# A change to a kernel

A Trainium2 kernel in raw Bass. Each change is traced through the code before it is run; then its result is given, and at the end why.

## The inputs

The reference program's inputs, by name, type and shape:

~~~text
x: float32 [50000, 64]
src: int32 [50000]
dst: int32 [50000]
edge_type_16: int32 [50000]
L0_gnn_weight: float32 [16, 64, 64]
L1_gnn_weight: float32 [8, 64, 64]
L1_gnn_w_comp: float32 [16, 8]
L1_gnn_h_bias: float32 [64]
L1_gnn_loop_weight: float32 [64, 64]
~~~

## The kernel

This version passes the check below. Parts that the changes do not touch are left out, as marked.

~~~python
from contextlib import ExitStack
import numpy as np
import concourse.bass as bass
from concourse import mybir
P = 128
D = 64
T = 4
RING = 4
A, B = 4, 4
WIN = 4
WINDOWS = ((0, 2), (40, 3), (80, WIN))
CUTS = tuple(n // RING for n, _ in WINDOWS[1:])
SHOWS_FROM = (6, 20, 10, 20)
SHOW_CUTS = tuple(sorted({*SHOWS_FROM, *CUTS}))
NG = 8
# ... lines 16 to 18 left out
AX = mybir.AxisListType
F32 = mybir.dt.float32
BF16 = mybir.dt.bfloat16
I32 = mybir.dt.int32
# ... lines 23 to 26 left out
class Step:
    def __init__(self, turn, u, total, past=0, least=None):
        self.fixed = isinstance(turn, int)
        self.turn, self.u, self.total, self.past = turn + u // RING, u % RING, total, past
        self.least = (turn if self.fixed else least) + u // RING
    def back(self, lag):
        return Step(self.turn, self.u - lag, self.total, self.past, self.least)
    @property
    def live(self):
        return not self.fixed or 0 <= RING * self.turn + self.u < self.total
    @property
    def n(self):
        return self.turn * RING + self.u
    def had(self, n):
        return not self.fixed or RING * self.turn + self.u >= n
    def count(self, each=1, ago=0):
        return (self.turn * RING + self.past * self.total + (self.u + 1 - ago)) * each
# ... lines 44 to 49 stand in the diff
def shows(s):
    return s.live and s.least >= SHOWS_FROM[s.u]
# ... lines 52 to 55 left out
def pipeline(eng, total, lags, step, past=0, head=1, cuts=()):
    end = total // RING
    written = -(-lags // RING)
    for s in range(RING * head):
        step(Step(s // RING, s % RING, total, past))
    first = head
    for cut in (*cuts, end):
        if cut > first:
            with eng.Fori(first, cut) as turn:
                for u in range(RING):
                    step(Step(turn, u, total, past, first))
        if cut < end:
            for n in range(RING * cut, RING * (cut + written)):
                step(Step(n // RING, n % RING, total, past))
        first = cut + written
    for s in range(RING * end, total + lags):
        step(Step(s // RING, s % RING, total, past))
def two_layer_rgcn(nc, x, src_cols, dst_rows, dst_cols, type_rows, type_cols, W0, V1, comp1, bias1, loop1, out):
    N = x.shape[0]
    R = W0.shape[0]
    NB = V1.shape[0]
    NT = padded_tiles(N)
    NF = N // P
    NR = N - NF * P
    ET = dst_cols.shape[1]
    QUADS = ET // T
    GROUPS = NT // NG
    TPP = dst_rows.shape[1] // P
# ... lines 84 to 89 stand in the diff
        def sb(name, shape, dt=F32):
            return ctx.enter_context(nc.sbuf_tensor(name, shape, dt))
        def psum(name, shape):
            return ctx.enter_context(nc.psum_tensor(name, shape, F32))
        def sem(name):
            return ctx.enter_context(nc.semaphore(name))
        mask_dram = nc.dram_tensor("mask_dram", [A, ET * P], BF16).ap()
# ... lines 97 to 103 stand in the diff
        row = sb("row", [P, 1])
# ... lines 105 to 124 stand in the diff
        type_a = sb("type_a", [P, EP], I32)
        mask_r = sb("mask_r", [P, A, EP], BF16)
        type_c = sb("type_c", [P, ET], I32)
        type_b = sb("type_b", [P, ET], I32)
        is_b = sb("is_b", [P, ET, B], U8)
        w0 = sb("w0", [P, 2, B, D])
        w1 = sb("w1", [P, 2 * B, D])
        wt = sb("wt", [P, 2 * B, D])
        v1 = sb("v1", [P, NB, D])
        comp = sb("comp", [P, 2 * B, NB])
        loopw = sb("loopw", [P, 2, D])
        bias = sb("bias", [P, D])
        bias_rest = sb("bias_rest", [P, D])
        bias_parts = sb("bias_parts", [P, NG, D], BF16)
        part_rows = sb("part_rows", [P, P], BF16)
        reach = sb("reach", [1, ET], I32)
        passes1 = sb("passes1", [P, 1], I32)
        idx = sb("idx", [P, RING, T], I32)
# ... lines 143 to 150 stand in the diff
        std = sb("std", [P, RING, NG])
        rstd = sb("rstd", [P, RING, NG])
        total = sb("total", [P, 2, T])
# ... lines 154 to 160 left out
        rest = sb("rest", [P, 2, T, D])
        low = sb("low", [P, 2, T, D], BF16)
# ... lines 163 to 172 stand in the diff
        ps_w = [psum(f"ps_w{i}", [P, 2, WC]) for i in range(2)]
        w0_in = sem("w0_in")
        const_in = sem("const_in")
# ... lines 176 to 184 stand in the diff
        mask_out = sem("mask_out")
        ready = sem("ready")
        class Layer:
            def __init__(s, n):
# ... lines 189 to 209 left out
                s.added = sem(f"added{n}")
                s.start = sem(f"start{n}")
# ... lines 212 to 218 stand in the diff
                s.win_lag = s.turn_lag + 3
                s.add_lag = s.turn_lag + 4
                s.head = 2
        layers = [Layer(0), Layer(1)]
        held = {name: sem(f"held_{name}") for name in ("pool", "sp", "dve")}
# ... lines 224 to 244 left out
        reach_made = sem("reach_made")
        quads_by_window = [n for n, _ in WINDOWS] + [QUADS]
        MOVES = 2 * len(WINDOWS)
        edge_tiles_by_window = [(T * n, T * quads_by_window[i + 1], w) for i, (n, w) in enumerate(WINDOWS)]
        acc_tiles = acc[:].rearrange("p (t d) -> p t d", d=D)
# ... lines 250 to 253 left out
        lowest = [NG * shown_before(q) for q in quads]
        REACHES = len(set(lowest))
# ... lines 256 to 263 stand in the diff
            return s.turn * (RING // 2) + (s.u // 2 + 1)
# ... lines 265 to 272 stand in the diff
        def place_uses(w):
# ... lines 274 to 305 stand in the diff
                    for u in range(RING):
                        sp.wait_ge(m_x1_out[u], 16 * ((GROUPS - u + RING - 1) // RING))
# ... lines 308 to 316 left out
                        sp.sem_inc(held["sp"], 1)
                    sp.dma_start(dense[:, w.u], x1_dram[:, bass.ds(shown_before(w) * (NG * D), NG * D)]
                                 ).then_inc(f_x1_in[w.u], 16)
            def show_stores(w):
                if shows(w):
                    sp.wait_ge(f_sum, shown_before(w) + (1 + w.past * SHOWN))
                    sp.sem_inc(held["sp"], 1)
# ... lines 324 to 337 stand in the diff
                            sp.wait_ge(L.masked_done, m.count(ago=RING))
                            sp.sem_inc(held["sp"], 1)
                        for p in range(2):
                            for a2 in range(2):
                                sp.dma_start(
                                    mask[a2 * D:a2 * D + D, m.u, p],
                                    mask_dram[2 * p + a2, bass.ds(m.n * (T * P), T * P)].unsqueeze(0)
                                    .broadcast_to([D, T * P])).then_inc(L.mask_in[m.u], 16)
# ... lines 346 to 375 stand in the diff
                b = s.back(3)
                if b.live:
# ... lines 378 to 382 left out
                        sp.sem_inc(held["sp"], 1)
                    sp.dma_start(x1_dram[:, columns], acc[:, columns]).then_inc(m_x1_out[b.u], 16)
                    sp.wait_ge(m_h[b.u % 2], halves(b))
                    sp.sem_inc(held["sp"], 1)
# ... lines 387 to 404 stand in the diff
            nc.gpsimd.memset(bias_parts[:], 0.0).then_inc(bias_made, 1)
            nc.gpsimd.memset(part_rows[:], 0.0).then_inc(bias_made, 1)
# ... lines 407 to 431 stand in the diff
                        pool.wait_ge(m_h[n % 2], (n - RING) // 2 + 1)
# ... lines 433 to 438 left out
                if h >= 0 and h % 2:
# ... lines 440 to 445 left out
                    nc.gpsimd.tensor_tensor(shown[:, r].rearrange("p (t d) -> p t d", d=D), tiles,
                                            rstd[:, r].unsqueeze(2).broadcast_to([P, NG, D]),
                                            ALU.mult).then_inc(m_h[1], 1)
            for n in range(GROUPS + 3):
# ... lines 450 to 460 stand in the diff
                        pe.wait_ge(L.masked_done, s.count(ago=2))
# ... lines 462 to 490 left out
                def step(s):
                    turned, made_, won = s.back(L.turn_lag), s.back(L.prod_lag), s.back(L.win_lag)
                    if turned.live:
                        turn_rows(turned)
                    if made_.live:
# ... lines 496 to 505 stand in the diff
            pe.wait_ge(bias_made, 8)
            def mid(s):
# ... lines 508 to 516 left out
                if b.live:
# ... lines 518 to 522 left out
                    for j in range(NG // 2):
                        mm = pe.matmul(loops(b)[:, j], hT_sb[:, b.u, j * P:j * P + P],
# ... lines 525 to 530 stand in the diff
            w_split = W0.rearrange("(p a b) d o -> a d p b o", p=2, a=2)
            v_split = V1.rearrange("c d o -> d c o")
            comp_split = comp1.rearrange("(p a b) c -> a p b c", p=2, a=2)
# ... lines 534 to 540 stand in the diff
                    act.dma_start(comp[half_p, p * B:p * B + B],
                                  comp_split[a2, p].unsqueeze(0).broadcast_to([D, B, NB])).then_inc(const_in, 16)
# ... lines 543 to 554 stand in the diff
                            act.wait_ge(L.rows_in[s.u][t // 2], s.uses(8 * T))
# ... lines 556 to 608 left out
                def step(s):
                    if s.back(L.pick_lag).live:
                        first(s.back(L.pick_lag))
                        if layer == 1:
                            far(s.back(L.pick_lag))
                            one_hot(s.back(L.pick_lag))
                    if layer == 1 and s.live:
                        double(s)
                    if layer == 0 and s.live:
                        total_rows(s)
                        negate(s)
                    if layer == 0 and s.back(1).live:
                        normalize(s.back(1))
# ... lines 622 to 632 stand in the diff
                if q.live:
# ... lines 634 to 667 left out
        def _(dve):
            steps = [0]
            def done(ins):
# ... lines 671 to 706 stand in the diff
                    if s.had(2):
                        dve.wait_ge(L.twice_done, s.count(ago=2))
# ... lines 709 to 743 left out
                def one_hot(s, t):
# ... lines 745 to 747 left out
                    if t % 2:
                        dve.wait_ge(L.chosen, s.count(each=B - 1) - (1 - t // 2) - 1)
                    nodes = window(s) * P
                    h = dve.tensor_scalar(hot[:, i, t, 0:nodes], iota[:, 0:nodes], rel[:, bass.ds(s.n * T + t, 1)],
# ... lines 752 to 775 stand in the diff
                    to = acc[:, bass.ds(at, columns)]
                    dve.tensor_tensor(to, ps_w[t // 2][:, t % 2, 0:columns], to, ALU.add).then_inc(L.added, 1)
                def show(w):
                    dve.wait_ge(L.added, w.count(each=T))
                    dve.wait_ge(f_x1_in[w.u], (place_uses(w) + 1) * 16)
# ... lines 781 to 790 stand in the diff
                    if layer == 1 and shows(s.back(L.add_lag)):
                        show(s.back(L.add_lag))
                    if lm:
                        if layer == 0:
                            one_hot(picked, 0)
                            one_hot(picked, 1)
                        choose(picked, 2)
# ... lines 798 to 815 stand in the diff
                    if lw:
                        add_window(won, 1, at[1])
                    if ln:
                        invert(s)
                    if lw:
                        add_window(won, 2, at[2])
                    if lt:
                        mask_rows(turned, 0)
                    if lw:
                        add_window(won, 3, at[3])
                    if ln:
# ... lines 827 to 886 stand in the diff
                q, h = s.back(3), s.back(4)
# ... lines 888 to 907 left out
                if h.live and h.u % 2 == 0:
# ... lines 909 to 912 left out
                    dve.tensor_tensor(shown[:, h.u].rearrange("p (t d) -> p t d", d=D), dense_tiles(h),
                                      rstd[:, h.u].unsqueeze(2).broadcast_to([P, NG, D]), ALU.mult).then_inc(m_h[0], 1)
            pipeline(dve, GROUPS, 4, mid, head=2)
# ... lines 916 to 921 stand in the diff
                columns = slice((SHOWN + j) * NG * D, (SHOWN + j + 1) * NG * D)
                dve.scalar_tensor_tensor(x1, acc[:, columns], 0.0, x1, ALU.max, ALU.add).then_inc(l_sum, 1)
# ... lines 924 to 928 left out
    src, dst, kind = (np.asarray(v).astype(np.int32) for v in (src, dst, edge_type_16))
# ... lines 930 to 948 left out
~~~

## The check

Each version is built for the chip and then run in the instruction-level simulator with its race detector on. The run must end, and the outputs must be finite and agree with the reference within bounds. A version can fail by a data race, a semaphore race, a deadlock, NaN or inf, wrong values, a read of memory that it has not written, or a refusal by the build. The simulator fills memory that was never written with NaN and refuses most reads of bytes that still belong to an earlier tile.

## Change 1, to the kernel above

~~~diff
--- before.py
+++ after.py
@@ -44,6 +44,9 @@
     def uses(self, each, ago=0):
         per_pass = (self.total - self.u + RING - 1) // RING
         return (self.turn + self.past * per_pass + (1 - ago)) * each
+    def copies(self, each):
+        per_pass = (self.total - self.u - 1) // RING
+        return (self.turn + self.past * per_pass) * each
 def window(s):
     n = RING * s.least + s.u
     return next(w for first, w in reversed(WINDOWS) if n >= first)
@@ -84,6 +87,7 @@
     EP = type_rows.shape[1]
     WC = WIN * D
     LAST = (NT - 1) * D
+    DUMP = (NT + WIN - 1) * D
     assert R == A * B and A == 4 and ET % T == 0 and D * 2 == P
     assert QUADS * T == NT and NF // T == QUADS - 1 and NF % T and NR
     with ExitStack() as ctx:
@@ -97,7 +101,7 @@
         span_dram = nc.dram_tensor("span_dram", [2, ET], I32).ap()
         x1_dram = nc.dram_tensor("x1_dram", [P, NT * D], F32).ap()
         h1_dram = nc.dram_tensor("h1_dram", [P * NT, D], F32).ap()
-        acc = sb("acc", [P, (NT + WIN - 1) * D])
+        acc = sb("acc", [P, DUMP + WC])
         iota_i = sb("iota_i", [P, WIN * P], I32)
         iota = sb("iota", [P, WIN * P], I16)
         row_i = sb("row_i", [P, 1], I32)
@@ -105,20 +109,22 @@
         ident = sb("ident", [P, P])
         eps = sb("eps", [P, 1])
         one = sb("one", [P, 1])
-        zero = sb("zero", [P, 1])
         src_i = sb("src_i", [P, ET], I32)
         src_h = sb("src_h", [P, ET], I32)
         dst_i = sb("dst_i", [P, ET], I32)
         low_i = sb("low_i", [P, ET], I32)
-        low_f = sb("low_f", [P, ET])
         rel0 = sb("rel0", [P, ET])
         rel = sb("rel", [P, ET])
         drow = sb("drow", [ET // TPP, TPP, P], I32)
         lohi = sb("lohi", [ET // TPP, 2, TPP], I32)
         span = sb("span", [P, 2, ET], I32)
-        wide = sb("wide", [P, ET], I32)
         widest = sb("widest", [P, 1], I32)
         passes = sb("passes", [P, 1], I32)
+        passes0 = sb("passes0", [P, 1], I32)
+        early = sb("early", [P, 1], I32)
+        early_f = sb("early_f", [P, 1])
+        dump = sb("dump", [1, 2], I32)
+        next_off = sb("next_off", [1, QUADS, T], I32)
         off0 = sb("off0", [1, QUADS, T], I32)
         off = sb("off", [1, QUADS, T], I32)
         type_r = sb("type_r", [P, EP], I32)
@@ -143,8 +149,7 @@
         mask = sb("mask", [P, RING, 2, T * P], BF16)
         sel = sb("sel", [P, RING, T, B], U8)
         rows = sb("rows", [P, RING, T, D])
-        x_part = sb("x_part", [P, RING, T, D])
-        first_pass = sb("first_pass", [P, 1])
+        spare = sb("spare", [P, 2, NG * D])
         sums = sb("sums", [P, RING, NG])
         mean = sb("mean", [P, RING, NG])
         spread = sb("spread", [P, RING, NG])
@@ -163,10 +168,13 @@
         hot = sb("hot", [P, 2, T, WIN * P], BF16)
         dense = sb("dense", [P, RING, NG * D])
         shown = sb("shown", [P, RING, NG * D])
+        low_f = dense[:, 0, 0:ET]
+        wide = dense[:, 1, 0:ET].bitcast(I32)
+        ahead = dense[:, 2, 0:ET].bitcast(I32)
         square_of_x1 = rows[:].rearrange("p (i r) t d -> p i (r t d)", i=2)
         hT_sb = masked[:].rearrange("p i q e -> p (i q) e")
         last_x1 = [shown[:, r] for r in range(RING)]
-        last_x1 += [x_part[:, 2 * r:2 * r + 2].rearrange("p i t d -> p (i t d)") for r in range(2)]
+        last_x1 += [spare[:, r] for r in range(2)]
         last_x1 += [w0[:].rearrange("k p b o -> k (p b o)")]
         ps_t = [psum(f"ps_t{i}", [P, T * P]) for i in range(2)]
         ps_y = [psum(f"ps_y{i}", [P, T, B, D]) for i in range(2)]
@@ -176,9 +184,17 @@
         bias_made = sem("bias_made")
         edges_in = sem("edges_in")
         src_in = sem("src_in")
-        acc_zero = sem("acc_zero")
-        zero_made = sem("zero_made")
+        tail_zero = sem("tail_zero")
         made = sem("made")
+        types_in = sem("types_in")
+        drow_in = sem("drow_in")
+        mask_made = sem("mask_made")
+        lohi_made = sem("lohi_made")
+        ident_made = sem("ident_made")
+        is_b_made = sem("is_b_made")
+        ahead_made = sem("ahead_made")
+        src_h_made = sem("src_h_made")
+        w1_made = sem("w1_made")
         c_dve = sem("c_dve")
         span_out = sem("span_out")
         span_in = sem("span_in")
@@ -212,7 +228,6 @@
                 s.moved = sem(f"moved{n}")
                 s.x_in = [sem(f"x_in{n}{i}") for i in range(RING)]
                 s.x_tail = sem(f"x_tail{n}")
-                s.x_added = sem(f"x_added{n}")
                 s.turn_lag = (2, 1)[n]
                 s.prod_lag = s.turn_lag + 1
                 s.pick_lag = s.turn_lag + 2
@@ -256,8 +271,8 @@
         HT_LAG, ACC_LAG = 4, 6
         SHOW_LOAD_LAG, SHOW_STORE_LAG = 6, 9
         LAST_STORES = len(last_x1) + 1
-        X_LAG = 4
-        HALF_ACC = NT // 2 * D
+        X_AHEAD = 2
+        LOADED = QUADS - 1 - X_AHEAD
         def dense_tiles(s):
             return dense[:, s.u].rearrange("p (t d) -> p t d", d=D)
         def halves(s):
@@ -265,8 +280,9 @@
         def loops(s):
             return ps_y[s.u % 2][:, 0:2].rearrange("n t b o -> n (t b o)").rearrange("n (j m) -> n j m", m=2 * D)
         def load_passes(eng, kind, layer):
-            count = passes1 if layer else passes
-            return nc.values_load(count[0:1, 0:1], engines=[kind], min_val=1, max_val=-(-NT // WINDOWS[0][1]) + layer,
+            eng.wait_ge(ready, 1)
+            count = passes1 if layer else passes0
+            return nc.values_load(count[0:1, 0:1], engines=[kind], min_val=1, max_val=-(-NT // WINDOWS[0][1]) + 1,
                                   skip_runtime_bounds_check_because="a span of node tiles over WIN")
         def high(words):
             return words.bitcast(BF16).rearrange("... (d two) -> ... d two", two=2)[..., 1]
@@ -274,32 +290,39 @@
             return w.turn - SHOWS_FROM[w.u] + w.past * shown_by_place[w.u]
         def group_dram(table, n):
             return table[bass.ds(n * (NG * P), NG * P), :].rearrange("(t p) d -> p t d", p=P)
-        def pass_start(eng, L, k):
-            eng.wait_ge(L.start, k + 1)
+        def layer_passes(eng, kind, layer, passing):
+            L = layers[layer]
+            if layer == 0:
+                passing(0)
+            with eng.Fori(1 - layer, load_passes(eng, kind, layer)) as k:
+                eng.wait_ge(L.start, k + layer)
+                passing(k)
         block = ctx.enter_context(nc.Block())
         @block.sync
         def _(sp):
-            sp.dma_start(drow[:], dst_rows.rearrange("q (t e) -> q t e", e=P)).then_inc(edges_in, 16)
-            sp.dma_start(type_r[:], type_rows).then_inc(edges_in, 16)
+            sp.dma_start(src_i[:], src_cols).then_inc(src_in, 16)
+            sp.dma_start(type_r[:], type_rows).then_inc(types_in, 16)
+            sp.dma_start(drow[:], dst_rows.rearrange("q (t e) -> q t e", e=P)).then_inc(drow_in, 16)
+            sp.dma_start(type_c[:], type_cols).then_inc(edges_in, 16)
             sp.dma_start(dst_i[:], dst_cols).then_inc(edges_in, 16)
-            sp.dma_start(type_c[:], type_cols).then_inc(edges_in, 16)
-            sp.dma_start(src_i[:], src_cols).then_inc(src_in, 16)
-            sp.wait_ge(c_dve, 4)
+            sp.wait_ge(mask_made, A)
+            sp.dma_start(mask_dram.rearrange("a (q e) -> q a e", e=EP), mask_r[:]).then_inc(mask_out, 16)
+            sp.wait_ge(lohi_made, 4)
             sp.dma_start(span_dram.rearrange("h (q t) -> q h t", t=TPP), lohi[:]).then_inc(span_out, 16)
             sp.wait_ge(span_out, 16)
             sp.dma_start(span[0:1], span_dram.unsqueeze(0)).then_inc(span_in, 16)
             sp.dma_start(low_i[:], span_dram[0].unsqueeze(0).broadcast_to([P, ET])).then_inc(span_in, 16)
-            sp.wait_ge(c_dve, 9)
-            sp.dma_start(mask_dram.rearrange("a (q e) -> q a e", e=EP), mask_r[:]).then_inc(mask_out, 16)
             sp.wait_ge(mask_out, 16)
             def x_load(L, s):
+                first = s.n * (T * D)
                 if not s.fixed or s.n < NF // T:
-                    sp.dma_start(x_part[:, s.u],
+                    sp.dma_start(acc[:, bass.ds(first, T * D)].rearrange("p (t d) -> p t d", d=D),
                                  x[bass.ds(s.n * (T * P), T * P), :].rearrange("(t p) d -> p t d", p=P)).then_inc(L.x_in[s.u], 16)
                 else:
-                    sp.dma_start(x_part[:, s.u, 0:NF % T],
+                    sp.wait_ge(tail_zero, 1)
+                    sp.dma_start(acc_tiles[:, s.n * T:NF],
                                  x[s.n * T * P:NF * P, :].rearrange("(t p) d -> p t d", p=P)).then_inc(L.x_in[s.u], 16)
-                    sp.dma_start(x_part[0:NR, s.u, NF % T], x[NF * P:N, :]).then_inc(L.x_tail, 16)
+                    sp.dma_start(acc_tiles[0:NR, NF], x[NF * P:N, :]).then_inc(L.x_tail, 16)
             def last_loads(s):
                 first = RING * SHOWS_FROM[0]
                 if s.fixed and s.n == first:
@@ -324,14 +347,13 @@
                     tiles = dense[:, w.u].rearrange("p (t d) -> p t d", d=D)
                     sp.dma_start(group_dram(out, shown_before(w)), tiles).then_inc(f_out[w.u], 16)
             def edge_loads(L, layer, index):
-                passes_r = load_passes(sp, mybir.EngineType.SP, layer)
-                def step(s):
+                def step(s, x_too):
                     if s.live:
                         if s.had(RING):
                             for h in range(2):
                                 sp.wait_ge(L.rows_in[s.u][h], s.uses(8 * T, ago=1))
                                 sp.sem_inc(held["sp"], 1)
-                        sp.dma_start(idx[:, s.u], index[:, bass.ds(s.n * T, T)]).then_inc(L.idx_in[s.u], 16)
+                            sp.dma_start(idx[:, s.u], index[:, bass.ds(s.n * T, T)]).then_inc(L.idx_in[s.u], 16)
                     m = s.back(L.turn_lag)
                     if m.live:
                         if m.had(RING):
@@ -346,30 +368,29 @@
                     if layer == 1:
                         last_loads(s)
                         show_loads(s.back(SHOW_LOAD_LAG))
-                    if layer == 0 and m.live:
-                        if m.had(RING):
-                            sp.wait_ge(L.x_added, m.count(ago=RING))
-                            sp.sem_inc(held["sp"], 1)
+                    if x_too and m.live:
                         x_load(L, m)
                     c = s.back(L.turn_lag + 1)
                     if c.live:
+                        if c.fixed and c.n == 0 and layer == 0:
+                            sp.wait_ge(is_b_made, B)
                         if c.had(RING):
                             sp.wait_ge(L.chosen, c.count(each=B - 1, ago=RING))
                             sp.sem_inc(held["sp"], 1)
                         sp.dma_start(sel[:, c.u], is_b[:, bass.ds(c.n * T, T)]).then_inc(L.sel_in[c.u], 16)
                     if layer == 1:
                         show_stores(s.back(SHOW_STORE_LAG))
-                with sp.Fori(0, passes_r) as k:
-                    pass_start(sp, L, k)
-                    pipeline(sp, QUADS, SHOW_STORE_LAG if layer else L.turn_lag + 1, step, k, head=L.head,
-                             cuts=SHOW_CUTS if layer else ())
+                def passing(k):
+                    x_too = layer == 0 and isinstance(k, int)
+                    pipeline(sp, QUADS, SHOW_STORE_LAG if layer else L.turn_lag + 1, lambda s: step(s, x_too), k,
+                             head=L.head, cuts=SHOW_CUTS if layer else ())
                     if layer == 1:
                         for u in range(RING):
                             sp.wait_ge(f_out[u], (k + 1) * (16 * shown_by_place[u]))
                             sp.sem_inc(held["sp"], 1)
                         sp.wait_ge(l_x1_in, (k + 1) * (16 * len(last_x1)))
                         sp.sem_inc(held["sp"], 1)
-            sp.wait_ge(ready, 1)
+                layer_passes(sp, mybir.EngineType.SP, layer, passing)
             sp.wait_ge(src_in, 16)
             edge_loads(layers[0], 0, src_i)
             def mid(s):
@@ -387,18 +408,22 @@
                     sp.dma_start(h1_columns[:, columns], shown[:, b.u]).then_inc(m_h_out[b.u], 16)
             h1_columns = h1_dram.rearrange("(p t) d -> p (t d)", p=P)
             pipeline(sp, GROUPS, 3, mid, head=2)
+            sp.wait_ge(src_h_made, 4)
             edge_loads(layers[1], 1, src_h)
             sp.wait_ge(l_out, 16 * LAST_STORES)
         @block.gpsimd
         def _(pool):
             nc.gpsimd.memset(loopw[:], 0.0).then_inc(made, 1)
-            nc.gpsimd.memset(zero[:], 0.0).then_inc(zero_made, 1)
             nc.gpsimd.iota(iota_i[:], pattern=[[1, WIN * P]], base=0, channel_multiplier=0).then_inc(made, 1)
             nc.gpsimd.iota(row_i[:], pattern=[[0, 1]], base=0, channel_multiplier=1).then_inc(made, 1)
             nc.gpsimd.memset(eps[:], EPS).then_inc(made, 1)
             nc.gpsimd.memset(one[:], 1.0).then_inc(made, 1)
-            nc.gpsimd.memset(first_pass[:], 1.0).then_inc(made, 1)
-            nc.gpsimd.memset(acc[:, 0:HALF_ACC], 0.0).then_inc(acc_zero, 1)
+            nc.gpsimd.memset(acc[:, NF * D:DUMP + WC], 0.0).then_inc(tail_zero, 1)
+            for i, (n0, w) in enumerate(WINDOWS):
+                n1 = min(quads_by_window[i + 1], LOADED)
+                nc.gpsimd.iota(ahead[:, n0 * T:n1 * T].rearrange("p (q t) -> p q t", t=T), pattern=[[T, n1 - n0], [0, T]],
+                               base=T * (n0 + 1 + X_AHEAD) - w, channel_multiplier=0).then_inc(ahead_made, 1)
+            nc.gpsimd.memset(ahead[:, LOADED * T:], NT).then_inc(ahead_made, 1)
             starts = [n for n in range(QUADS) if n == 0 or lowest[n] != lowest[n - 1]] + [QUADS]
             for n0, n1 in zip(starts, starts[1:]):
                 nc.gpsimd.memset(reach[:, n0 * T:n1 * T], lowest[n0]).then_inc(reach_made, 1)
@@ -407,25 +432,26 @@
             pool.wait_ge(bias_made, 2)
             for r in range(0, 3 * D // 2, D // 2):
                 nc.gpsimd.memset(part_rows[r:r + 1], 1.0).then_inc(bias_made, 1)
-            def gathers(L, layer, table):
-                passes_r = load_passes(pool, mybir.EngineType.Pool, layer)
+            def gathers(L, layer, table, index):
                 def gather(s):
                     if not s.live:
                         return
-                    pool.wait_ge(L.idx_in[s.u], s.uses(16))
+                    direct = s.fixed and s.n < RING
+                    if not direct:
+                        pool.wait_ge(L.idx_in[s.u], s.copies(16))
                     if s.had(RING):
                         pool.wait_ge(L.twice_done, s.count(ago=RING))
                     pool.sem_inc(held["pool"], 1)
                     for t in range(T):
+                        at = index[:, s.n * T + t:s.n * T + t + 1] if direct else idx[:, s.u, t:t + 1]
                         nc.gpsimd.indirect_dma_start(
                             out=rows[:, s.u, t], out_offset=None, in_=table,
-                            in_offset=bass.IndirectOffsetOnAxis(ap=idx[:, s.u, t:t + 1], axis=0),
+                            in_offset=bass.IndirectOffsetOnAxis(ap=at, axis=0),
                         ).then_inc(L.rows_in[s.u][t // 2], 16)
-                with pool.Fori(0, passes_r) as k:
-                    pass_start(pool, L, k)
-                    pipeline(pool, QUADS, 0, gather, k, head=2)
-            pool.wait_ge(ready, 1)
-            gathers(layers[0], 0, x)
+                layer_passes(pool, mybir.EngineType.Pool, layer,
+                             lambda k: pipeline(pool, QUADS, 0, gather, k, head=2))
+            pool.wait_ge(src_in, 16)
+            gathers(layers[0], 0, x, src_i)
             def mid(n):
                 if n < GROUPS:
                     if n >= RING:
@@ -450,11 +476,11 @@
                 mid(n)
             for u in range(RING):
                 pool.wait_ge(m_h_out[u], 16 * ((GROUPS - u + RING - 1) // RING))
-            gathers(layers[1], 1, h1_dram)
+            pool.wait_ge(src_h_made, 4)
+            gathers(layers[1], 1, h1_dram, src_h)
         @block.tensor
         def _(pe):
             def edge_products(L, weights, layer):
-                passes_r = load_passes(pe, mybir.EngineType.PE, layer)
                 def turn_rows(s):
                     pe.wait_ge(L.twice_done, s.count())
                     if s.had(2):
@@ -496,10 +522,9 @@
                         products(made_)
                     if won.live:
                         windows(won)
-                with pe.Fori(0, passes_r) as k:
-                    pass_start(pe, L, k)
-                    pipeline(pe, QUADS, L.win_lag, step, k, head=L.head, cuts=CUTS)
-            pe.wait_ge(ready, 1)
+                layer_passes(pe, mybir.EngineType.PE, layer,
+                             lambda k: pipeline(pe, QUADS, L.win_lag, step, k, head=L.head, cuts=CUTS))
+            pe.wait_ge(ident_made, 1)
             pe.wait_ge(w0_in, 16 * 4)
             edge_products(layers[0], lambda p: w0[:, p].rearrange("k b o -> k (b o)"), 0)
             pe.wait_ge(const_in, 16 * 9)
@@ -525,6 +550,7 @@
                                        loopw[:].rearrange("k a o -> k (a o)"), start=False, stop=j == NG // 2 - 1)
                     mm.then_inc(m_loop, 1)
             pipeline(pe, GROUPS, 4, mid, head=2)
+            pe.wait_ge(w1_made, 2 * NB - 1)
             edge_products(layers[1], lambda p: w1[:, p * B:p * B + B].rearrange("k b o -> k (b o)"), 1)
         @block.scalar
         def _(act):
@@ -534,7 +560,7 @@
             for a2 in range(2):
                 for p in range(2):
                     act.dma_start(w0[a2 * D:a2 * D + D, p], w_split[a2, :, p]).then_inc(w0_in, 16)
-            act.wait_ge(made, 6)
+            act.wait_ge(made, 5)
             for a2 in range(2):
                 half_p = slice(a2 * D, a2 * D + D)
                 for p in range(2):
@@ -543,12 +569,7 @@
                 act.dma_start(v1[half_p], v_split).then_inc(const_in, 16)
                 act.dma_start(loopw[half_p, a2], loop1).then_inc(const_in, 16)
             act.dma_start(bias[:], bias1.unsqueeze(0).broadcast_to([P, D])).then_inc(const_in, 16)
-            act.wait_ge(zero_made, 1)
-            rest_acc = acc[:, HALF_ACC:]
-            act.activation(rest_acc, zero[:, 0:1].broadcast_to([P, rest_acc.shape[1]]), ACT.Copy).then_inc(acc_zero, 1)
-            act.wait_ge(ready, 1)
             def edge_scalars(L, layer):
-                passes_r = load_passes(act, mybir.EngineType.Activation, layer)
                 def total_rows(s):
                     for t in range(T):
                         if t % 2 == 0:
@@ -622,11 +643,11 @@
                     if layer == 0 and s.live:
                         square(s)
                         deviation(s)
-                with act.Fori(0, passes_r) as k:
-                    pass_start(act, L, k)
+                def passing(k):
                     if layer == 1:
                         act.wait_ge(L.moved, (k + 1) * MOVES)
                     pipeline(act, QUADS, L.pick_lag, step, k, head=L.head, cuts=CUTS)
+                layer_passes(act, mybir.EngineType.Activation, layer, passing)
             edge_scalars(layers[0], 0)
             def mid(s):
                 q = s.back(1)
@@ -671,36 +692,87 @@
                 steps[0] += 1
                 ins.then_inc(c_dve, 1)
                 dve.wait_ge(c_dve, steps[0])
-            dve.wait_ge(edges_in, 16 * 4)
-            dve.wait_ge(src_in, 16)
-            done(dve.tensor_reduce(lohi[:, 0], drow[:], AX.X, ALU.min))
-            done(dve.tensor_scalar(lohi[:, 0], lohi[:, 0], P.bit_length() - 1, None, ALU.arith_shift_right))
-            done(dve.tensor_reduce(lohi[:, 1], drow[:], AX.X, ALU.max))
-            done(dve.tensor_scalar(lohi[:, 1], lohi[:, 1], P.bit_length() - 1, None, ALU.arith_shift_right))
+            dve.wait_ge(made, 5)
+            done(dve.tensor_copy(iota[:], iota_i[:]))
+            done(dve.tensor_copy(row[:], row_i[:]))
+            dve.tensor_scalar(ident[:], iota[:, 0:P], row[:, 0:1], None, ALU.is_equal).then_inc(ident_made, 1)
+            dve.wait_ge(types_in, 16)
             done(dve.tensor_scalar(type_a[:], type_r[:], B.bit_length() - 1, None, ALU.arith_shift_right))
             for a in range(A):
-                done(dve.tensor_scalar(mask_r[:, a], type_a[:], float(a), None, ALU.is_equal))
+                dve.tensor_scalar(mask_r[:, a], type_a[:], float(a), None, ALU.is_equal).then_inc(mask_made, 1)
+            dve.wait_ge(drow_in, 16)
+            for h, op in enumerate((ALU.min, ALU.max)):
+                dve.tensor_reduce(lohi[:, h], drow[:], AX.X, op).then_inc(lohi_made, 1)
+                dve.wait_ge(lohi_made, 2 * h + 1)
+                dve.tensor_scalar(lohi[:, h], lohi[:, h], P.bit_length() - 1, None,
+                                  ALU.arith_shift_right).then_inc(lohi_made, 1)
+            dve.wait_ge(edges_in, 32)
             done(dve.tensor_scalar(type_b[:], type_c[:], B - 1, None, ALU.bitwise_and))
             for b in range(B):
-                done(dve.tensor_scalar(is_b[:, :, b], type_b[:], float(b), None, ALU.is_equal))
-            dve.wait_ge(made, 6)
-            done(dve.tensor_copy(iota[:], iota_i[:]))
-            done(dve.tensor_copy(row[:], row_i[:]))
-            done(dve.tensor_scalar(ident[:], iota[:, 0:P], row[:, 0:1], None, ALU.is_equal))
-            dve.wait_ge(span_in, 32)
-            done(dve.tensor_tensor(wide[0:1], span[0:1, 1], span[0:1, 0], ALU.subtract))
-            for e0, e1, w in edge_tiles_by_window:
-                part = wide[0:1, e0:e1]
-                by, bits = {2: (1, 1), 3: (171, 9), 4: (1, 2)}[w]
-                assert all(by * n >> bits == n // w for n in range(NT))
-                done(dve.tensor_scalar(part, part, by, None, ALU.mult))
-                done(dve.tensor_scalar(part, part, bits, None, ALU.arith_shift_right))
-            done(dve.tensor_reduce(widest[0:1], wide[0:1], AX.X, ALU.max))
-            done(dve.tensor_scalar(passes[0:1], widest[0:1], 1, None, ALU.add))
-            dve.nop().then_inc(layers[0].start, 1)
-            dve.nop().then_inc(ready, 1)
+                dve.tensor_scalar(is_b[:, :, b], type_b[:], float(b), None, ALU.is_equal).then_inc(is_b_made, 1)
+            def make_places():
+                dve.wait_ge(span_in, 32)
+                done(dve.tensor_copy(low_f[:], low_i[:]))
+                done(dve.tensor_copy(rel[:], dst_i[:]))
+                done(dve.scalar_tensor_tensor(rel[:], low_f[:], float(-P), rel[:], ALU.mult, ALU.add))
+                by_quad = span[0:1, 0].rearrange("p (q t) -> p q t", t=T)
+                done(dve.tensor_scalar(off[:], by_quad, D, None, ALU.mult))
+                for e0, e1, w in edge_tiles_by_window:
+                    done(dve.tensor_scalar(rel0[:, e0:e1], rel[:, e0:e1], float(w * P), None, ALU.add))
+                    done(dve.tensor_scalar(off0[:, e0 // T:e1 // T], off[:, e0 // T:e1 // T], w * D, None, ALU.subtract))
+            def find_early():
+                dve.wait_ge(ahead_made, len(WINDOWS) + 1)
+                done(dve.tensor_tensor(wide[:], low_i[:], ahead[:], ALU.subtract))
+                done(dve.tensor_reduce(widest[:], wide[:], AX.X, ALU.max))
+                done(dve.tensor_scalar(early[:], widest[:], 1, None, ALU.is_ge))
+                done(dve.tensor_scalar(early_f[:], early[:], float(2 * WIN * P), None, ALU.mult))
+                done(dve.scalar_tensor_tensor(rel[:], rel[:], early_f[:, 0:1], rel0[:], ALU.add, ALU.min))
+                done(dve.tensor_scalar(dump[:, 0:1], early[0:1], DUMP, None, ALU.mult))
+                done(dve.tensor_scalar(dump[:, 1:2], early[0:1], -2 * WIN * D, None, ALU.mult))
+                here, after, below = (places[:].rearrange("p q t -> p (q t)") for places in (off, next_off, off0))
+                done(dve.tensor_tensor(after, here, dump[:, 1:2].broadcast_to([1, ET]), ALU.add))
+                done(dve.tensor_tensor(after, after, below, ALU.max))
+                done(dve.tensor_tensor(here, here, dump[:, 0:1].broadcast_to([1, ET]), ALU.max))
+            def make_sources():
+                dve.wait_ge(src_in, 16)
+                dve.tensor_scalar(wide[:], src_i[:], P - 1, None, ALU.bitwise_and).then_inc(src_h_made, 1)
+                dve.wait_ge(src_h_made, 1)
+                dve.tensor_scalar(wide[:], wide[:], NT, None, ALU.mult).then_inc(src_h_made, 1)
+                dve.tensor_scalar(src_h[:], src_i[:], P.bit_length() - 1, None,
+                                  ALU.arith_shift_right).then_inc(src_h_made, 1)
+                dve.wait_ge(src_h_made, 3)
+                dve.tensor_tensor(src_h[:], src_h[:], wide[:], ALU.add).then_inc(src_h_made, 1)
+                dve.wait_ge(src_h_made, 4)
+                dve.wait_ge(const_in, 16 * 9)
+                dve.wait_ge(bias_made, 5)
+                for i, r in enumerate(range(0, 3 * D // 2, D // 2)):
+                    words = bias if i == 0 else bias_rest
+                    wide_words = (high(words[:]) if i < 2 else words[:])[r:r + 1].unsqueeze(1).broadcast_to([1, NG, D])
+                    dve.tensor_copy(bias_parts[r:r + 1], wide_words).then_inc(bias_made, 1)
+                    if i < 2:
+                        dve.wait_ge(bias_made, 6 + i)
+                        done(dve.tensor_tensor(bias_rest[:], words[:], high(words[:]), ALU.subtract))
+            def count_passes():
+                done(dve.tensor_tensor(wide[0:1], span[0:1, 1], span[0:1, 0], ALU.subtract))
+                for e0, e1, w in edge_tiles_by_window:
+                    part = wide[0:1, e0:e1]
+                    by, bits = {2: (1, 1), 3: (171, 9), 4: (1, 2)}[w]
+                    assert all(by * n >> bits == n // w for n in range(NT))
+                    done(dve.tensor_scalar(part, part, by, None, ALU.mult))
+                    done(dve.tensor_scalar(part, part, bits, None, ALU.arith_shift_right))
+                done(dve.tensor_reduce(widest[0:1], wide[0:1], AX.X, ALU.max))
+                done(dve.tensor_scalar(passes[0:1], widest[0:1], 1, None, ALU.add))
+                done(dve.tensor_tensor(passes0[0:1], passes[0:1], early[0:1], ALU.add))
+                dve.wait_ge(reach_made, REACHES)
+                done(dve.tensor_tensor(reach[:], span[0:1, 0], reach[:], ALU.subtract))
+                done(dve.tensor_reduce(widest[0:1], reach[:], AX.X, ALU.min))
+                done(dve.tensor_scalar(widest[0:1], widest[0:1], 0, None, ALU.is_lt))
+                done(dve.tensor_scalar(passes1[0:1], passes[0:1], 2, None, ALU.is_ge))
+                done(dve.tensor_tensor(passes1[0:1], passes1[0:1], widest[0:1], ALU.max))
+                done(dve.tensor_tensor(passes1[0:1], passes1[0:1], passes[0:1], ALU.add))
+                dve.nop().then_inc(ready, 1)
+            between = (make_places, find_early, make_sources, count_passes)
             def edge_sums(L, layer):
-                passes_r = load_passes(dve, mybir.EngineType.DVE, layer)
                 def invert(s):
                     i = s.u % 2
                     dve.wait_ge(L.std_done, s.count())
@@ -752,24 +824,15 @@
                                           None, ALU.is_equal)
                     if t == T - 1:
                         h.then_inc(L.hot_done, 1)
-                def add_x(s):
-                    dve.wait_ge(L.x_in[s.u], s.uses(16))
-                    if s.fixed and s.n == NF // T:
-                        dve.wait_ge(L.x_tail, (s.past + 1) * 16)
-                    before = s.back(X_LAG)
-                    if before.live:
-                        dve.wait_ge(L.added, before.count(each=T))
-                    if s.had(1):
-                        dve.wait_ge(L.x_added, s.count(ago=1))
-                    to = acc[:, bass.ds(s.n * (T * D), T * D)]
-                    dve.scalar_tensor_tensor(to, x_part[:, s.u].rearrange("p t d -> p (t d)"), first_pass[:, 0:1],
-                                             to, ALU.mult, ALU.add).then_inc(L.x_added, 1)
+                def wait_for_x(s):
+                    last = s.fixed and s.n >= LOADED
+                    x_of = Step((QUADS - 1) // RING, (QUADS - 1) % RING, QUADS) if last else s.back(-X_AHEAD)
+                    dve.wait_ge(L.x_in[x_of.u], x_of.uses(16))
+                    if last:
+                        dve.wait_ge(L.x_tail, 16)
                 def add_window(s, t, at):
                     if t % 2 == 0:
                         dve.wait_ge(L.win_done, s.count(each=2) - (1 - t // 2))
-                    before = s.back(1 - X_LAG)
-                    if layer == 0 and t == 0 and before.live:
-                        dve.wait_ge(L.x_added, before.count())
                     if s.had(1) or t > 0:
                         dve.wait_ge(L.added, s.count(each=T) - (T - t))
                     columns = window(s) * D
@@ -781,10 +844,9 @@
                     tiles = dense[:, w.u]
                     dve.scalar_tensor_tensor(tiles, acc[:, bass.ds(shown_before(w) * (NG * D), NG * D)], 0.0, tiles,
                                              ALU.max, ALU.add).then_inc(f_sum, 1)
-                def step(s):
-                    turned, x_of, picked, won = (
-                        s.back(lag) for lag in (L.turn_lag - 1, L.turn_lag, L.pick_lag, L.add_lag - 1))
-                    ln, lx = layer == 0 and s.live, layer == 0 and x_of.live
+                def step(s, first_pass):
+                    turned, picked, won = (s.back(lag) for lag in (L.turn_lag - 1, L.pick_lag, L.add_lag - 1))
+                    ln = layer == 0 and s.live
                     lt, lm, lw = turned.live, picked.live, won.live
                     if lm:
                         choose(picked, 1)
@@ -798,18 +860,18 @@
                     if lw:
                         at = nc.values_load_multi_w_load_instructions(
                             off[:, bass.ds(won.n, 1)].rearrange("p q t -> p (q t)"), engines=[mybir.EngineType.DVE],
-                            min_val=0, max_val=LAST,
+                            min_val=0, max_val=DUMP,
                             skip_runtime_bounds_check_because="the windows are held to acc where they are set")[1]
                     if lm:
                         if layer == 0:
                             one_hot(picked, 2)
                             one_hot(picked, 3)
                         choose(picked, 3)
-                    if lx:
-                        add_x(x_of)
                     if lm:
                         split_rest(picked)
                     if lw:
+                        if first_pass:
+                            wait_for_x(won)
                         add_window(won, 0, at[0])
                     if lm:
                         split_low(picked)
@@ -827,60 +889,35 @@
                         offset(s)
                     if lt:
                         mask_rows(turned, 1)
-                with dve.Fori(0, passes_r) as k:
+                    if first_pass and s.fixed and s.n < len(between):
+                        between[s.n]()
+                def move():
                     for e0, e1, w in edge_tiles_by_window:
                         by = float(w * P) if layer else float(-w * P)
                         dve.tensor_scalar(rel[:, e0:e1], rel[:, e0:e1], by, None, ALU.add).then_inc(L.moved, 1)
-                        part = off[:, e0 // T:e1 // T]
-                        dve.tensor_scalar(part, part, w * D, LAST, ALU.add, ALU.min).then_inc(L.moved, 1)
-                    dve.wait_ge(L.moved, (k + 1) * MOVES + (0 if layer else k))
-                    pipeline(dve, QUADS, L.add_lag, step, k, head=L.head, cuts=SHOW_CUTS if layer else CUTS)
+                        part = (off if layer else next_off)[:, e0 // T:e1 // T]
+                        if layer:
+                            dve.tensor_scalar(part, part, w * D, LAST, ALU.add, ALU.min).then_inc(L.moved, 1)
+                        else:
+                            dve.tensor_scalar(part, part, w * D, None, ALU.add).then_inc(L.moved, 1)
+                def passing(k):
+                    first_pass = layer == 0 and isinstance(k, int)
+                    if layer == 1:
+                        move()
+                        dve.wait_ge(L.moved, (k + 1) * MOVES)
+                    elif not first_pass:
+                        move()
+                        dve.wait_ge(L.moved, k * (MOVES + 1) - 1)
+                        dve.tensor_scalar(off[:], next_off[:], LAST, None, ALU.min).then_inc(L.moved, 1)
+                        dve.wait_ge(L.moved, k * (MOVES + 1))
+                    pipeline(dve, QUADS, L.add_lag, lambda s: step(s, first_pass), k, head=L.head,
+                             cuts=SHOW_CUTS if layer else CUTS)
                     dve.wait_ge(L.added, (k + 1) * (QUADS * T))
-                    if layer == 0:
-                        dve.wait_ge(L.x_added, (k + 1) * QUADS)
-                        dve.memset(first_pass[:], 0.0).then_inc(L.moved, 1)
-                        dve.wait_ge(L.moved, (k + 1) * (MOVES + 1))
-                    else:
+                    if layer == 1:
                         dve.wait_ge(f_sum, (k + 1) * SHOWN)
                         dve.wait_ge(l_x1_in, (k + 1) * (16 * len(last_x1)))
                     dve.nop().then_inc(L.start, 1)
-            done(dve.tensor_copy(low_f[:], low_i[:]))
-            done(dve.tensor_copy(rel[:], dst_i[:]))
-            done(dve.scalar_tensor_tensor(rel0[:], low_f[:], float(-P), rel[:], ALU.mult, ALU.add))
-            by_quad = span[0:1, 0].rearrange("p (q t) -> p q t", t=T)
-            done(dve.tensor_scalar(off0[:], by_quad, D, None, ALU.mult))
-            for e0, e1, w in edge_tiles_by_window:
-                done(dve.tensor_scalar(rel0[:, e0:e1], rel0[:, e0:e1], float(w * P), None, ALU.add))
-                done(dve.tensor_scalar(off0[:, e0 // T:e1 // T], off0[:, e0 // T:e1 // T], w * D, None, ALU.subtract))
-            done(dve.tensor_copy(rel[:], rel0[:]))
-            done(dve.tensor_copy(off[:], off0[:]))
-            done(dve.tensor_scalar(wide[:], src_i[:], P - 1, None, ALU.bitwise_and))
-            done(dve.tensor_scalar(wide[:], wide[:], NT, None, ALU.mult))
-            done(dve.tensor_scalar(src_h[:], src_i[:], P.bit_length() - 1, None, ALU.arith_shift_right))
-            done(dve.tensor_tensor(src_h[:], src_h[:], wide[:], ALU.add))
-            dve.wait_ge(reach_made, REACHES)
-            done(dve.tensor_tensor(reach[:], span[0:1, 0], reach[:], ALU.subtract))
-            done(dve.tensor_reduce(widest[0:1], reach[:], AX.X, ALU.min))
-            done(dve.tensor_scalar(widest[0:1], widest[0:1], 0, None, ALU.is_lt))
-            done(dve.tensor_scalar(passes1[0:1], passes[0:1], 2, None, ALU.is_ge))
-            done(dve.tensor_tensor(passes1[0:1], passes1[0:1], widest[0:1], ALU.max))
-            done(dve.tensor_tensor(passes1[0:1], passes1[0:1], passes[0:1], ALU.add))
-            dve.wait_ge(const_in, 16 * 9)
-            for c in range(NB):
-                to = w1 if c == 0 else wt
-                done(dve.tensor_tensor(to[:], v1[:, c].unsqueeze(1).broadcast_to([P, 2 * B, D]),
-                                       comp[:, :, c:c + 1].broadcast_to([P, 2 * B, D]), ALU.mult))
-                if c:
-                    done(dve.tensor_tensor(w1[:], w1[:], wt[:], ALU.add))
-            dve.wait_ge(bias_made, 5)
-            for i, r in enumerate(range(0, 3 * D // 2, D // 2)):
-                words = bias if i == 0 else bias_rest
-                wide_words = (high(words[:]) if i < 2 else words[:])[r:r + 1].unsqueeze(1).broadcast_to([1, NG, D])
-                dve.tensor_copy(bias_parts[r:r + 1], wide_words).then_inc(bias_made, 1)
-                if i < 2:
-                    dve.wait_ge(bias_made, 6 + i)
-                    done(dve.tensor_tensor(bias_rest[:], words[:], high(words[:]), ALU.subtract))
-            dve.wait_ge(acc_zero, 2)
+                layer_passes(dve, mybir.EngineType.DVE, layer, passing)
             edge_sums(layers[0], 0)
             dve.nop().then_inc(x1_done, 1)
             def mid(s):
@@ -916,6 +953,15 @@
             done(dve.tensor_scalar(rel[:], rel0[:], -1.0, None, ALU.mult))
             done(dve.tensor_copy(off[:], off0[:]))
             dve.nop().then_inc(layers[1].start, 1)
+            for c in range(NB):
+                to = w1 if c == 0 else wt
+                if c:
+                    dve.wait_ge(w1_made, 2 * c - 1)
+                dve.tensor_tensor(to[:], v1[:, c].unsqueeze(1).broadcast_to([P, 2 * B, D]),
+                                  comp[:, :, c:c + 1].broadcast_to([P, 2 * B, D]), ALU.mult).then_inc(w1_made, 1)
+                if c:
+                    dve.wait_ge(w1_made, 2 * c)
+                    dve.tensor_tensor(w1[:], w1[:], wt[:], ALU.add).then_inc(w1_made, 1)
             dve.wait_ge(m_acc, GROUPS)
             edge_sums(layers[1], 1)
             for j, x1 in enumerate(last_x1):
~~~

### Trace

1. Hunks in order.
- `copies(each)` is added: a count of idx loads per slot.
- `DUMP = (NT + WIN - 1) * D`. `acc` grows to `DUMP + WC` columns.
- `zero`, `x_part` and `first_pass` go. `passes0`, `early`, `early_f`, `dump`, `next_off` and `spare` come. `low_f`, `wide` and `ahead` become views of `dense`.
- Start-up semaphores are split up. `acc_zero`, `zero_made` and `x_added` go.
- `layer_passes` runs layer 0's pass 0 outside a loop, then `Fori(1, passes0)`.
- SP: start-up DMAs are reordered. `x_load` writes `acc` directly, idx is loaded only from quad 4 on, and `is_b_made` is waited for.
- Pool: tail memset, `ahead` iotas, direct indices for the first four gathers.
- PE and ACT: waits replaced.
- DVE: preparation is cut into four `between` parts. `add_x` becomes `wait_for_x`, and offsets come from `next_off`. `w1` is made after the middle part.

2. Space. `x_part` took 4*4*64*4 = 4096 bytes and `spare` takes 2*512*4 = 4096. `acc` grows by WC*4 = 1024 bytes and `next_off` adds ET*4, while the old `low_f` and `wide` free 2*ET*4. On balance the space shrinks a little.

3. Do the views of `dense` fit, and are they free? Each place has NG*D = 512 four-byte words, which holds ET in the low hundreds. Printed users of `dense` come after layer 0: the middle part and the layer 1 shows. `low_f`, `wide` and `ahead` are used only by the start-up memsets and iotas and by the `between` functions at steps 0 to 3. They use different places 0, 1 and 2.

4. Are the early-case numbers right?
- With early = 0, `rel = min(rel, rel + w*P)` gives rel. `next_off = max(off, off - w*D)` gives off, and `off = max(off, 0)` stays.
- With early = 1, rel + 1024 against rel0 gives rel0. `next_off` is max(off - 512, off - w*D), which is off0 since w*D <= 256. off becomes DUMP, since every off <= LAST < DUMP.
- Pass 1 then moves rel by -w*P and `next_off` by +w*D, back to the first window. `passes0 = passes + early` supplies the extra pass.
- DUMP + 4*64 columns fits `acc`, and `max_val=DUMP` admits the address.

5. Who writes the dump columns first? `memset(acc[:, NF * D:DUMP + WC], 0.0)` precedes the iotas on Pool. DVE waits `ahead_made` for `len(WINDOWS) + 1` = 4, which later Pool instructions raise. The tail loads wait `tail_zero`. The Trainium skill warns that Q7 cores do not wait for each other, but each instruction completes only when all eight are done and each core takes instructions in order. The later completion therefore covers the memset.

6. Gather counts. For slot u, quad u + 4t has had t copies: `copies` gives t*16 at pass 0. Per pass it counts (total - u - 1)//4, one less than the number of uses, matching `if s.had(RING)` around the idx load. The first four gathers read `src_i` or `src_h` after `src_in` or `src_h_made` 4. A reload waits `rows_in` of the previous use, so no idx count is ambiguous.

7. Do start-up waits close a cycle? SP waits `mask_made` 4, then `lohi_made` 4. DVE makes both before any wait on span data. `const_in` needs ACT to pass `made` 5, which Pool gives early. `reach_made` comes before Pool's gathers. DVE's step 0 needs ACT's layer 0 results, which need the gathers and the constants. `ready` is raised in `count_passes`, between[3], before any engine needs it to leave pass 0. No cycle appears.

8. Pass barriers. Layer 0 waits `L.start >= k` from k = 1, and DVE raises it after each pass. `moved` at pass k: (k-1)*7 + 6 = 7k - 1, then 7k, as waited with MOVES = 6. Layer 1 keeps k + 1. These agree.

9. Now the x loads. SP at step 2 loads quad 0 into acc tiles 0..3, at step 3 quad 1 into tiles 4..7, at step 4 quad 2, and so on. Each raises its own `x_in[u]`. DVE adds quad 0's windows at step 5 (add_lag - 1 = 5). Before that, `wait_for_x` takes `s.back(-X_AHEAD)`: for n = 0 this is quad 2, so only `x_in[2] >= 16` is waited for. For n = 1 it is quad 3, `x_in[3] >= 16`. For n = 2 it is quad 4, `x_in[0] >= 32`.

10. Is quad 0's load known to be complete when n = 0 adds? In the non-early case a low tile of 0 gives off = 0, and `dve.tensor_tensor(to, ps_w..., to, ALU.add)` reads and writes tiles 0..1. The first wait on `x_in[0]` comes at n = 2, and the first on `x_in[1]` at n = 3. Other completions DVE has seen (`mask_in`, `sel_in`, `rows_in` through other engines) belong to other DMAs. SP itself never waits on `x_in`. The removed `add_x` had waited on `x_in[s.u]` for each quad from 0.

11. Could the queue order close it, since loads 0, 1 and 2 are all issued by SP? The Trainium skill's DMA page says completion is not FIFO per issuing engine, and that the later DMA's semaphore at 16 does not show an earlier one has landed, apart from the strongly ordered write per SDMA engine. Loads 0 and 2 have the same 128-partition shape, so on silicon they spread over the same 16 engines, and load 2's full 16 would in practice cover load 0. Whether the race detector grants that is not shown. The printed code elsewhere waits each place's own semaphore.

12. Is `x_in[2] >= 16` even unambiguous? Load 6 also raises `x_in[2]`. Before issuing it at SP step 8, SP has waited `masked_done` 3 (DVE step 3) and `chosen` for quad 0 (DVE step 4). The DVE wait is in step 5, after both. The old hold `sp.wait_ge(L.x_added, m.count(ago=RING))` is gone. Loads 2 and 6 can thus be in flight together. Unless another wait of DVE's shows load 2 landed first, this is the skill's hazard of two DMAs sharing one semaphore, and it recurs along the ring.

13. End of the pass. n = LOADED waits quad QUADS - 1 and `x_tail`. Quad QUADS - 2 was waited for at n = LOADED - 1. Loop trips of `won` lag by five, so a non-fixed n stays below LOADED. This end is covered; the front is not.

14. Weighing. Arithmetic, space, counts and barriers hold. The open places are acc tiles 0..7, written by x loads 0 and 1 and read by the first windows without a wait on `x_in[0]` or `x_in[1]`, and behind that the shared counts of `x_in[u]`. The unwaited load concerns the very first window add and holds on every schedule, so it ranks first. The forecast is a data race between SP's x load and DVE's window add. A pass remains possible if DMAs of one queue count as ordered.

Verdict before the run: it fails with a data race (chance of passing: 40 in 100).

### Result

The version passed the check. It also gave the right result on a Trainium2 chip.

## Why change 1 passed

A near version failed with a data race:

~~~text
RaceCondition: Single-core race (core 0)
WRITE(idx) without proper synchronization with prior op WRITE(idx) that updates idx_in00 to 16, but this WRITE only waited on idx_in00 >= 0. Both are SDMA packets (numbered per (queue, engine) ring, over the whole run, in the order their producers registered them): prior is packets on HWDGE queue of SP (qSPDynamicHW) engines 0,1,2,3,4,5,6,7,8,9,10,11,12,13,14,15 (#9 on engine 0); current is packets on HWDGE queue of SP (qSPDynamicHW) engines 0,1,2,3,4,5,6,7,8,9,10,11,12,13,14,15 (#24 on engine 0): same ring (engine 0), but no packet from #9 up to (not including) #24 carries DMB or WB, and a bi [cut]
[cut]
~~~

From that version to this one:

~~~diff
--- before.py
+++ after.py
@@ -45,4 +45,7 @@
         per_pass = (self.total - self.u + RING - 1) // RING
         return (self.turn + self.past * per_pass + (1 - ago)) * each
+    def copies(self, each):
+        per_pass = (self.total - self.u - 1) // RING
+        return (self.turn + self.past * per_pass) * each
 def window(s):
     n = RING * s.least + s.u
@@ -351,5 +354,5 @@
                                 sp.wait_ge(L.rows_in[s.u][h], s.uses(8 * T, ago=1))
                                 sp.sem_inc(held["sp"], 1)
-                        sp.dma_start(idx[:, s.u], index[:, bass.ds(s.n * T, T)]).then_inc(L.idx_in[s.u], 16)
+                            sp.dma_start(idx[:, s.u], index[:, bass.ds(s.n * T, T)]).then_inc(L.idx_in[s.u], 16)
                     m = s.back(L.turn_lag)
                     if m.live:
@@ -436,5 +439,5 @@
                     direct = s.fixed and s.n < RING
                     if not direct:
-                        pool.wait_ge(L.idx_in[s.u], s.uses(16))
+                        pool.wait_ge(L.idx_in[s.u], s.copies(16))
                     if s.had(RING):
                         pool.wait_ge(L.twice_done, s.count(ago=RING))
~~~

The near version loaded `idx` for quads 0 to 3 as well, though `direct` gathers read `src_i` and never wait on `idx_in`. At quad 4, SP's wait on `rows_in` showed only that the gather had ended. Hence the message: a second WRITE of `idx` that "only waited on idx_in00 >= 0", on one ring with no barrier packet. In this version the load stands under `if s.had(RING):`, so quad 4's load is the slot's first. Quad 8's load waits `rows_in` of quad 4, whose gather waited `s.copies(16)`, 16 in pass 0. The count drops by one per pass, matching the loads.

The boldest new access is the window add after `wait_for_x`. `ahead` holds quad n's window to tiles below 4(n+3), so quad 0 may touch x loads 0, 1 and 2 while only `x_in[2]` is waited for. The likely closure is the DMA page: an increment is a strongly ordered write that lands after every earlier write of that engine. The three loads have one 128-partition shape on one SP queue, so they use the same 16 engines, and load 2's full 16 covers the others. The near message concerns two writes where the second had waited for nothing that shows the first had landed, so it does not contradict this.

The trace in hindsight. Step 10's facts are right: the first windows are added with no wait on `x_in[0]` or `x_in[1]`. Step 13's "the front is not" and step 14's forecast went wrong, because they took those missing waits as an open race. Step 11 had stated the rule that likely closes it, the strongly ordered increment over the same 16 engines, and set it aside because "Whether the race detector grants that is not shown". Step 14 even said "holds on every schedule", against step 11's own finding. The printed `base=T * (n0 + 1 + X_AHEAD) - w` shows that the design counts on load n + 2 covering all earlier ones, a bound the trace never derived.

Step 12's concern, loads 2 and 6 sharing `x_in[2]`, is likely closed by the same rule: before its wait on `x_in[2]` DVE has waited for `mask_in` and `sel_in` loads that SP issued behind load 2, over the same 16 engines. Neither the simulator nor the chip run showed harm.

Step 6 has the idx counts right, but never asked about write after write on `idx`, the place where the near version broke.

To carry over. When a consumer stops waiting for a buffer's load, check that the load is dropped too, or that something else shows it landed before its next overwrite. Where one wait stands for earlier DMAs by the strongly ordered increment alone, check that all are on one queue and that the DMA waited for uses all the engines of the earlier ones.
